# A change to a kernel

A Trainium2 kernel in raw Bass. Each change is traced through the code before it is run; then its result is given, and at the end why.

## The inputs

From the reference program:

~~~python
kernel_name = 'mk_hybrid_d1_jaxref_r8_972ff3'
~~~

The reference program's inputs, by name, type and shape:

~~~text
L0_attn_a_query: float32 [4, 512, 128]
L0_attn_a_W_qkv: float32 [384, 128]
L0_attn_a_b_qkv: float32 [384]
L0_attn_a_W_out: float32 [128, 128]
L0_attn_a_b_out: float32 [128]
L0_attn_a_weight_q: float32 [16, 3, 8]
L0_attn_a_weight_v: float32 [16, 3, 8]
L0_attn_b_Wq: float32 [128, 128]
L0_attn_b_bq: float32 [128]
L0_attn_b_Wk: float32 [128, 128]
L0_attn_b_bk: float32 [128]
L0_attn_b_Wv: float32 [128, 128]
L0_attn_b_bv: float32 [128]
L0_attn_b_Wo: float32 [128, 128]
L0_attn_b_bo: float32 [128]
L0_attn_b_Ws: float32 [16, 128]
L0_attn_b_bs: float32 [16]
L0_ffn_Wg: float32 [128, 8]
L0_ffn_W1: float32 [8, 128, 256]
L0_ffn_W2: float32 [8, 256, 128]
~~~

## The kernel

This version passes the check below. Parts that the changes do not touch are left out, as marked.

~~~python
from contextlib import ExitStack
import concourse.bass as bass
from concourse import mybir
F32 = mybir.dt.float32
F16 = mybir.dt.float16
BF16 = mybir.dt.bfloat16
ALU = mybir.AluOpType
ACT = mybir.ActivationFunctionType
AX_X = mybir.AxisListType.X
P = 128
B, L, D = 4, 512, 128
T = L // P
H, DH = 16, 8
GROUPS, HG = 4, 4
E, HID = 8, 256
HALVES = HID // P
N_GLOBAL = 64
K_TOP = L // 4
ROUNDS = K_TOP // 8
SLOT = 32
LN_EPS = 1e-5
SCALE = float(1.0 / (DH ** 0.5))
KW = L + N_GLOBAL + K_TOP
KG0, KS0 = L, L + N_GLOBAL
TAKEN = -3.0e38
OFF = -1.0e30
SHIFT = 24
LOCAL, GLOBAL, TOP = range(3)
BANDS = [(0, 16, 0), (16, 32, 1), (32, 64, 2), (64, 128, None)]
UNITS_Q = HG * (T + 2)
UNITS = HG * T + HG + HG // 2
ROWS = T + 2
LEAD = 8
PT_RING = 8
SCORE_RING = 3
PART = DH + 1
NG = B * GROUPS
class Steps:
    def __init__(self, eng, sem):
        self.eng, self.sem, self.n = eng, sem, 0
    def link(self, ins):
        self.n += 1
        ins.then_inc(self.sem, 1)
        self.eng.wait_ge(self.sem, self.n)
def key_range(t):
    return max(t - 1, 0), min(t + 1, T - 1) + 1
def q_unit(w):
    if w < HG * T:
        return divmod(w, T)
    k, i = divmod(w - HG * T, HG)
    return i, T + 1 - k
def scored(u):
    return min(NG * UNITS_Q, UNITS_Q + LEAD + (u + 1) * UNITS_Q // UNITS)
def scored_beside(g, u):
    return range(scored(g * UNITS + u - 1), scored(g * UNITS + u))
def row_unit(u):
    return min(u // HG, T + 1), u - HG * min(u // HG, T + 1)
def row_of(unit):
    g, u = divmod(unit, UNITS)
    return g * ROWS + min(u // HG, T + 1)
QK_AT, NORM_AT, KV_AT, AGAIN_AT = 0, 9, 13, 20
PAIR = 2
ROWS_SEL = PAIR * SLOT
SCORES_AT = (2, 3)
FIRST_ROUNDS = {(2, 4): 1, (2, 5): 1, (2, 6): 2, (3, 0): 2, (3, 1): 2, (3, 2): 2, (3, 3): 2, (3, 4): 1, (3, 5): 2, (3, 6): 1}
FIRST_SCORES = {(3, 4): range(0, 3), (3, 5): range(3, 6), (3, 6): range(6, 9), (3, 7): range(9, 12)}
ZERO_AT = {(0, 3): (1, 0), (0, 4): (1, 1), (0, 7): (1, 2), (1, 0): (1, 3), (1, 3): (2, 0), (1, 4): (2, 1), (1, 7): (2, 2),
           (2, 0): (2, 3), (2, 4): (0, 0), (2, 6): (0, 1), (2, 7): (0, 2), (3, 0): (0, 3)}
MORE_ROUNDS = {(g, u) for g in range(5) for u in range(1, 22, 3)} - {(4, 13), (4, 16), (4, 19)}
WAVE = 3
JT = WAVE * T
NT = (2 * JT * P + E * (P - 1)) // P
REGION = JT * P
SLOTS = E * REGION + P
ROW_W = D + 16
UNUSED = 4096
IN_RING, Y_RING = 8, 4
READ = 4
DENSE = (B - WAVE) * E
TILES_AHEAD = (3, 2, 3, 3)
TILES_BESIDE = (5, 5, 5, 5, 0, 0, 0, 0)
SUM_AT = {6: (0, 1), 7: (2,)}
GATE_PARTS = 6
TAILS = {(4, 16): (0, 0), (5, 16): (0, 1), (6, 16): (0, 2), (7, 16): (0, 3),
         (8, 16): (1, 0), (9, 16): (1, 1), (10, 16): (1, 2), (11, 16): (1, 3),
         (12, 16): (2, 0), (12, 18): (2, 1), (13, 7): (2, 2), (13, 16): (2, 3)}
NORMS = {(6, 6): 0, (10, 6): 1, (13, 5): 2}
EXPS = {(7, 18): 0, (11, 18): 1, (13, 18): 2}
GATES = {(7, 19): (0, 0), (7, 21): (0, 1), (8, 1): (0, 2), (8, 3): (0, 3), (8, 5): (0, 4), (8, 6): (0, 5),
         (11, 19): (1, 0), (11, 21): (1, 1), (12, 1): (1, 2), (12, 3): (1, 3), (12, 5): (1, 4), (12, 6): (1, 5),
         (13, 19): (2, 0), (13, 21): (2, 1), (14, 1): (2, 2), (14, 3): (2, 3), (14, 5): (2, 4), (14, 6): (2, 5)}
ROUTES = {(8, 7): 0, (12, 7): 1, (14, 6): 2}
SLOTS_AT = {(8, 8): 0, (12, 8): 1, (14, 7): 2}
TABLE_STEPS = {(14, 11): 0, (14, 14): 1, (14, 17): 2}
SCATTERS = {9: (0, range(0, 4)), 10: (0, range(4, 8)), 13: (1, range(0, 8)), 14: (2, range(0, 8))}
SEL_GROUP, SEL_AT, POS_AT = 5, 7, 11
# ... lines 97 to 117 left out
def tiles_ahead(k):
    first = sum(TILES_AHEAD[:k])
    return range(first, first + TILES_AHEAD[k])
def tiles_beside(m, half):
    first = sum(TILES_AHEAD) + sum(TILES_BESIDE[:m])
    middle, last = first + (TILES_BESIDE[m] + 1) // 2, first + TILES_BESIDE[m]
    return range(first, middle) if half == 0 else range(middle, last)
def down_bank(m):
    return 2 if m < DENSE // 2 or m % 2 == 0 else 3
def slot_count(slot):
    return len(range(slot, NT, Y_RING))
def build(nc, x, w_qv, w_out, haar, haar_inv, chan, rows, w_gate, w1, w2, w_qkv, w_s, w_o,
          ident, band_q, band_k, tri, iota, tie, kshift, out):
    ctx = ExitStack()
    with ctx:
        def sb(name, shape, dt=F32):
            return ctx.enter_context(nc.sbuf_tensor(name, shape, dt))
        def sem(name):
            return ctx.enter_context(nc.semaphore(name))
        WQV = sb("WQV", [P, 2 * D])
        WOUT = sb("WOUT", [P, D])
        HAAR = sb("HAAR", [P, P])
        HINV = sb("HINV", [P, P])
        CHAN = sb("CHAN", [P, 10])
        ROW = sb("ROW", [P, 5 * D])
        WG = sb("WG", [P, E])
# ... lines 144 to 146 left out
        WQKV = sb("WQKV", [P, 3 * D])
        WS = sb("WS", [P, SLOT])
        WO = sb("WO", [P, D])
        IDENT = sb("IDENT", [P, P])
        BANDQ = sb("BANDQ", [P, 3 * P])
        BANDK = sb("BANDK", [P, 2, P], BF16)
        POS = sb("POS", [P, T, P])
# ... lines 154 to 156 left out
        IDB = sb("IDB", [P, P], BF16)
        IDH = sb("IDH", [P, P], F16)
        TRI = sb("TRI", [P, 2, P], BF16)
        IOTA = sb("IOTA", [P, P], BF16)
        TIE = sb("TIE", [P, E, E])
        KSH = sb("KSH", [P, 3])
        WPROD = sb("WPROD", [P, 3])
        BQV = sb("BQV", [P, 2])
        HALF = sb("HALF", [P, T])
        ZERO = sb("ZERO", [P, 1])
        X = sb("X", [P, B * T, D])
        XNT_ALL = sb("XNT_ALL", [P, B * L])
        COMB = sb("COMB", [P, B * T, E])
        QKV = sb("QKV", [P, B * T, 3 * D])
        VG = sb("VG", [P, B, D])
        STAT = {n: sb(f"STAT_{n}", [P, T, 6]) for n in "agct"}
        MV = {n: sb(f"MV_{n}", [P, T, 2]) for n in "agct"}
        VE = {n: sb(f"VE_{n}", [P, T]) for n in "agct"}
        RSTD = {n: sb(f"RSTD_{n}", [P, T]) for n in "agct"}
        XN = {n: sb(f"XN_{n}", [P, T, D]) for n in "agct"}
        XB = [sb(f"XB{n}", [P, T, D]) for n in range(2)]
        HXT = sb("HXT", [P, L])
        QS = sb("QS", [P, L])
        VS = sb("VS", [P, L])
        PR = sb("PR", [P, L])
        CS = sb("CS", [P, L])
        GM = sb("GM", [P, T])
        GL = sb("GL", [P, T, E])
        GE = sb("GE", [P, T, E])
        GP = sb("GP", [P, T, E])
        GT = sb("GT", [P, T, E, E])
        GQ = sb("GQ", [P, T, E, E])
        GR = sb("GR", [P, T, E])
        SC = sb("SC", [P, L])
        SW = sb("SW", [P, L])
        M8 = sb("M8", [P, 8])
        SEL = sb("SEL", [P, T, P], BF16)
        QST = [sb(f"QST{n}", [P, T, H, SLOT], F16) for n in range(2)]
        KST = [sb(f"KST{n}", [P, T, H, SLOT], F16) for n in range(2)]
        V32 = [sb(f"V32{n}", [P, T, H, SLOT]) for n in range(2)]
        VR = sb("VR", [P, T, H, DH])
        V3 = [sb(f"V3{n}", [P, T, H, 3, DH], BF16) for n in range(2)]
        VGZ = [sb(f"VGZ{n}", [P, H, SLOT]) for n in range(2)]
        OH = [sb(f"OH{n}", [P, HG, T, P], BF16) for n in range(2)]
        QT1 = [sb(f"QT1{n}", [P, L], F16) for n in range(2)]
        QT2 = [sb(f"QT2{n}", [P, L], F16) for n in range(2)]
        KALL = [sb(f"KALL{n}", [P, KW], F16) for n in range(2)]
        KZ_LATER = [[sb(f"KZ{n}{i}", [P, L]) for i in range(HG)] for n in "BC"]
        KZ = [[r[:, :].bitcast(F16) for r in (QS, VS, PR, HXT)],
              *([r[:, :].bitcast(F16) for r in later] for later in KZ_LATER)]
        VSEL = [sb(f"VSEL{n}", [P, HG, SLOT]) for n in range(3)]
        JUNK = [XN[n][:, :, :].rearrange("p t d -> p (t d)") for n in "ac"]
        PT = [sb(f"PT{n}", [P, L]) for n in range(PT_RING)]
        RELU = PT[0:4]
        HID_T = [PT[4:6], PT[6:8]]
        OS = sb("OS", [P, L])
        RD = sb("RD", [P, T * HG, 3])
        NRM = sb("NRM", [P, T * HG, 3, DH])
        AT = sb("AT", [P, T, D])
        ATT = CS
        U32 = mybir.dt.uint32
        MSK = sb("MSK", [P, JT, E], BF16)
        IDX = sb("IDX", [P, 2, JT], U32)
        IDY = sb("IDY", [P, Y_RING], U32)
        PIDX = sb("PIDX", [P, 1])
        EBASE = sb("EBASE", [P, E])
        K128 = sb("K128", [P, JT])
        TILEI = sb("TILEI", [P, NT])
        TABLE = sb("TABLE", [P, NT], mybir.dt.int32)
        small = XN["g"][:, :, :].rearrange("p t d -> p (t d)")
        GW, GK, GS = (small[:, n * T * E:(n + 1) * T * E].rearrange("p (t e) -> p t e", t=T) for n in range(3))
        NTE, FIRST, LAST, COUNT = (small[:, P + n * E:P + (n + 1) * E] for n in range(4))
        TE, TS = (small[:, 2 * P + n * NT:2 * P + (n + 1) * NT] for n in range(2))
        QKV_A, QKV_B = (QKV[:, lo:hi, :].rearrange("p n c -> p (n c)") for lo, hi in ((0, JT), (JT, B * T)))
        XROW = QKV_A[:, 0:2 * JT * ROW_W].rearrange("p (k j c) -> p k j c", k=2, j=JT)
        QKV_A = QKV_A[:, 2 * JT * ROW_W:]
        YST = [QKV_A[:, n * D:(n + 1) * D] for n in range(Y_RING)]
        XTS = [QKV_B[:, IN_RING * ROW_W + n * P:IN_RING * ROW_W + (n + 1) * P] for n in range(2)]
        TR = [QKV_A[:, Y_RING * P + n * HID:Y_RING * P + (n + 1) * HID] for n in range(2)]
        XT_IN = [QKV_B[:, n * ROW_W:(n + 1) * ROW_W] for n in range(IN_RING)]
        OH_FREE = [oh[:].rearrange("p h t q -> p (h t q)").bitcast(F32) for oh in OH]
        TH = [OH_FREE[0][:, n * HID:(n + 1) * HID] for n in range(2)]
        WST = [*KZ_LATER[0], *KZ_LATER[1]]
        YB = [[r.rearrange("p (t d) -> p t d", t=T) for r in pair]
              for pair in ((QS[:, :], VS[:, :]), (PR[:, :], HXT[:, :]), (OH_FREE[1][:, 0:L], OH_FREE[1][:, L:2 * L]))]
        XS = nc.dram_tensor("xs", [SLOTS, ROW_W], F32)
        YT = nc.dram_tensor("yt", [2 * JT * P, D], F32)
        BANK = [ctx.enter_context(nc.psum_tensor(f"BANK{n}", [P, 512], F32)) for n in range(8)]
        UP_BANK, DOWN_BANK = BANK[0:2], BANK[2:4]
        A_BANK, C_BANK = BANK[4:7], BANK[7]
        OUT_BANK = BANK[0]
        P2_BANK = BANK[1:4]
        P1_BANK = BANK[4:7]
        MISC = BANK[7]
        T_BANK, U_BANK, D_BANK = BANK[4], BANK[5:7], BANK[3]
# ... lines 252 to 263 left out
        S = {n: sem(n) for n in names}
        F = [{n: sem(f"ffn{f}_{n}") for n in ("up", "relu", "square", "square_act", "down", "acc")}
             for f in range(2)]
        TILE_IN = [S[f"tile_in{n}"] for n in range(IN_RING)]
        Y_OUT = [S[f"y_out{n}"] for n in range(Y_RING)]
        Y_IN = [S["y_in0"], S["y_in1"], S["y_in2"]]
        KEYS_IN = [S["keys_in0"], S["keys_in1"]]
        TOP_KEYS_IN = [S["top_keys_in0"], S["top_keys_in1"]]
        USES = shared_bank_uses()
        def spread_done(g):
            return 16 * HG * (g // 2 + 1)
        def full(*use):
            return USES[use] + 1
        def free(*use):
            return USES[use]
        def seq(b):
            return slice(b * T, (b + 1) * T)
        def cols(b, t=None):
            return slice(b * L, (b + 1) * L) if t is None else slice(b * L + t * P, b * L + (t + 1) * P)
        def c_bank(c, t):
            return C_BANK if c < B - 1 else BANK[3 if t % 2 == 0 else 0]
        def t_norm(b, t):
            return XROW[:, 0, b * T + t, 0:D] if b < WAVE else XN["t"][:, t, :]
        def c_norm(c):
            return XN["c"] if c < B - 1 else XN["t"]
        def score_bank(w):
            return BANK[6] if w == 0 else BANK[1]
        def sel_columns(w):
            return slice(w * ROWS_SEL, (w + 1) * ROWS_SEL)
        def heads(x):
            return x.rearrange("p t (h d) -> p t h d", h=H)
# ... lines 295 to 314 left out
            def spread(g, lo, hi, done):
                for i in range(HG):
                    r = slice(32 * i, 32 * i + 32)
                    sp.dma_start(KZ[g % 3][i][r, lo:hi], KALL[g % 2][r, lo:hi]).then_inc(done, 16)
# ... lines 319 to 344 left out
            def store(b):
                sp.dma_start(out[:, seq(b), :], X[:, seq(b), :]).then_inc(S["stored"], 16)
# ... lines 347 to 360 left out
        def _(pool):
            steps = Steps(pool, S["pool_step"])
            link = steps.link
            def rstd(n, b):
                pool.wait_ge(S[n + "_mv"], b + 1)
                link(nc.gpsimd.tensor_scalar(VE[n][:, :], MV[n][:, :, 1], LN_EPS, None, ALU.add))
                nc.gpsimd.tensor_tensor(RSTD[n][:, :], VE[n][:, :], HALF[:, :], ALU.pow).then_inc(S[n + "_rstd"], 1)
            def with_bias(b, row):
                bias = ROW[:, row * D:(row + 1) * D].unsqueeze(1).to_broadcast([P, T, D])
                return nc.gpsimd.tensor_tensor(XB[b % 2][:, :, :], X[:, seq(b), :], bias, ALU.add)
# ... lines 371 to 404 left out
            def onehot(g):
                if g >= 2:
                    pool.wait_ge(S["misc_full"], full("kv", g - 2))
                for i in range(HG):
                    c = g // GROUPS * SLOT + g % GROUPS * HG + i
                    for t in range(T):
                        last = nc.gpsimd.tensor_scalar(OH[g % 2][:, i, t, :], IOTA[:, :], POS[:, t, c:c + 1], None, ALU.is_equal)
                last.then_inc(S["onehot"], 1)
            def attended(g):
                pool.wait_ge(S["misc_free"], free("norm", g) + 1)
                link(nc.gpsimd.tensor_tensor(SUM2[:, :, :], NRM[:, :, 0, :], NRM[:, :, 1, :], ALU.add))
                c = g % GROUPS * HG * DH
                o = AT[:, :, c:c + HG * DH].rearrange("p t (i d) -> p t i d", i=HG)
                two = SUM2[:, :, :].rearrange("p (t i) d -> p t i d", t=T)
                third = NRM[:, :, 2, :].rearrange("p (t i) d -> p t i d", t=T)
                nc.gpsimd.tensor_tensor(o, two, third, ALU.add).then_inc(S["att_done"], 1)
            def scatter(b, n):
                j, k = b * T + n // 2, n % 2
                if n == 0:
                    pool.wait_ge(S["zeroed"], 16)
                    pool.wait_ge(S["r_idx"], b + 1)
                    pool.wait_ge(S["g_twice"], b + 1)
                nc.gpsimd.indirect_dma_start(
                    XS[:, :], bass.IndirectOffsetOnAxis(ap=IDX[:, k, j:j + 1], axis=0), XROW[:, k, j, :], None,
                    bounds_check=SLOTS - 1, oob_is_err=False).then_inc(S["scattered"], 16)
            def tile_out(n):
                slot = n % Y_RING
                pool.wait_ge(S["tile_y"], n + 1)
                nc.gpsimd.indirect_dma_start(
                    YT[:, :], bass.IndirectOffsetOnAxis(ap=IDY[:, slot:slot + 1], axis=0), YST[slot], None,
                    bounds_check=2 * JT * P - 1, oob_is_err=False).then_inc(Y_OUT[slot], 16)
# ... lines 436 to 452 left out
            pool.wait_ge(S["rest_in"], 160)
            nc.gpsimd.tensor_copy(BANDK[:, :, :], BANDK32[:, :].rearrange("p (s i) -> p s i", s=2))
            nc.gpsimd.tensor_copy(TRI[:, :, :], TRI32[:, :].rearrange("p (s i) -> p s i", s=2))
            nc.gpsimd.tensor_copy(IOTA[:, :], IOTA32[:, :])
            nc.gpsimd.tensor_copy(IDB[:, :], IDENT[:, :])
            nc.gpsimd.tensor_copy(IDH[:, :], IDENT[:, :]).then_inc(S["consts_ready"], 1)
            pool.wait_ge(S["consts_ready"], 1)
# ... lines 460 to 506 left out
        def _(act):
# ... lines 508 to 528 left out
            def c_step(s, c):
                if s == 2:
                    act.wait_ge(S["c_t"], c + 1)
                    bank = C_BANK if c < B - 1 else BANK[0]
                    nc.scalar.copy(XNT_ALL[:, cols(c)], bank[:, :]).then_inc(S["c_t_s"], 1)
            def scores_out(w):
                act.wait_ge(S["sel_score"], w + 1)
                if w:
                    act.wait_ge(S["sel_t"], w)
                nc.scalar.activation(SC[0:ROWS_SEL, :], score_bank(w)[0:ROWS_SEL, :], ACT.Identity,
                                     bias=CHAN[0:ROWS_SEL, 8:9]).then_inc(S["sel_score_s"], 1)
            def tail(b, k):
                if k == 0:
                    act.wait_ge(S["misc_full"], full("tail", b, 0))
                    nc.scalar.activation(ATT[:, :], MISC[:, :], ACT.Copy, scale=1.0 / 3.0).then_inc(S["misc_free"], 1)
                elif k == 2:
                    act.wait_ge(S["misc_full"], full("tail", b, 2))
                    nc.scalar.copy(XNT_ALL[:, cols(b)], MISC[:, :]).then_inc(S["misc_free"], 1)
                    if b < WAVE:
                        j = slice(b * T, (b + 1) * T)
                        nc.scalar.copy(XROW[:, 1, j, 0:D], XROW[:, 0, j, 0:D]).then_inc(S["g_twice"], 1)
            def t_exp(b):
                act.wait_ge(S["misc_free"], free("tail", b, 3) + 1)
                nc.scalar.activation(GE[:, :, :], GL[:, :, :], ACT.Exp).then_inc(S["t_exp"], 1)
# ... lines 553 to 572 left out
            def zero(dst):
                n = dst.shape[1]
                return nc.scalar.copy(dst, ZERO[:, 0:1].to_broadcast([P, n]))
# ... lines 576 to 591 left out
            def queries_qk(g):
                act.wait_ge(S["misc_full"], full("qk", g))
                nc.scalar.copy(QT1[g % 2][:, :], MISC16[:, 0:L])
            def local_keys_qk(g):
                if g >= 2:
                    act.wait_ge(KEYS_IN[g % 2], spread_done(g - 2))
                nc.scalar.activation(KALL[g % 2][:, 0:L], MISC16[:, L:2 * L], ACT.Identity, bias=KSH[:, LOCAL:LOCAL + 1])
            def global_keys_qk(g):
                nc.scalar.activation(KALL[g % 2][:, KG0:KS0], MISC16[:, L:L + N_GLOBAL], ACT.Identity,
                                     bias=KSH[:, GLOBAL:GLOBAL + 1]).then_inc(S["misc_free"], 1)
# ... lines 602 to 623 left out
            def transposed_again(g):
                act.wait_ge(S["misc_full"], full("again", g))
                nc.scalar.copy(QT2[g % 2][:, :], MISC16[:, 0:L]).then_inc(S["misc_free"], 1)
            def probability(g, u):
                r, n = row_unit(u)
                u += g * UNITS
                act.wait_ge(S["p2_done"], u + 1)
                if u >= PT_RING:
                    act.wait_ge(S["pv_done"], row_of(u - PT_RING) + 1)
                lo, hi = key_range(r) if r < T else (0, T)
                w = (hi - lo) * P
                nc.scalar.activation(PT[u % PT_RING][:, 0:w], P2_BANK[u % SCORE_RING][:, 0:w], ACT.Exp,
                                     scale=SCALE).then_inc(S["exp_done"], 1)
            def outputs(g):
                act.wait_ge(S["pv_done"], (g + 1) * ROWS)
                if g:
                    act.wait_ge(S["misc_full"], full("norm", g - 1))
                nc.scalar.copy(OS[:, :], OUT_BANK[:, :]).then_inc(S["out_s"], 1)
            def stack_first_parts(b):
                q, k = heads(QKV[:, seq(b), 0:D]), heads(QKV[:, seq(b), D:2 * D])
                nc.scalar.copy(QST[b % 2][:, :, :, 0:DH], q)
                nc.scalar.copy(KST[b % 2][:, :, :, 0:DH], k)
                nc.scalar.copy(QST[b % 2][:, :, :, DH:2 * DH], q)
                nc.scalar.copy(KST[b % 2][:, :, :, 2 * DH:3 * DH], k).then_inc(S["stack_hi"], 1)
            def value_first_parts(b):
                act.wait_ge(S["pv_done"], (b - 1) * GROUPS * ROWS)
                v = heads(QKV[:, seq(b), 2 * D:3 * D])
                nc.scalar.copy(V32[b % 2][:, :, :, 0:DH], v)
                nc.scalar.copy(V3[b % 2][:, :, :, 0, :], v).then_inc(S["value_hi"], 1)
# ... lines 653 to 678 left out
            def tile_copy(n):
                act.wait_ge(S["tile_t"], n + 1)
                nc.scalar.copy(XTS[n % 2], T_BANK[:, 0:P]).then_inc(S["tile_xt"], 1)
            def tile_hidden(n):
                act.wait_ge(S["tile_up"], n + 1)
                nc.scalar.activation(TR[n % 2], U_BANK[n % 2][:, 0:HID], ACT.Relu).then_inc(S["tile_relu"], 1)
                if n >= 2:
                    act.wait_ge(S["tile_down"], n - 1)
                act.wait_ge(S["tile_relu"], n + 1)
                nc.scalar.activation(TH[n % 2], TR[n % 2], ACT.Square).then_inc(S["tile_sq"], 1)
            def tile_step(i):
                if i + 1 < NT:
                    tile_hidden(i + 1)
                if i + 3 < NT:
                    tile_copy(i + 3)
# ... lines 694 to 726 left out
        def _(dve):
            steps = Steps(dve, S["dve_step"])
            link = steps.link
            def stats(n, b):
                for t in range(T):
                    last = nc.vector.bn_stats(STAT[n][:, t, :], X[:, b * T + t, :])
                link(last)
                for t in range(T):
                    last = nc.vector.bn_aggr(MV[n][:, t, :], STAT[n][:, t, :])
                last.then_inc(S[n + "_mv"], 1)
            def normalize(n, b, to=None):
                dve.wait_ge(S[n + "_rstd"], b + 1)
                to = to or XN[n]
                for t in range(T):
                    dst = t_norm(b, t) if n == "t" else to[:, t, :]
                    last = nc.vector.tensor_scalar(dst, X[:, b * T + t, :], MV[n][:, t, 0:1],
                                                   RSTD[n][:, t:t + 1], ALU.subtract, ALU.mult)
                last.then_inc(S[n + "_xn"], 1)
            def gate_differences(logits, done):
                link(nc.vector.reduce_max(GM[:, :], logits, AX_X))
                nc.vector.tensor_tensor(GL[:, :, :], logits, GM[:, :].unsqueeze(2).to_broadcast([P, T, E]),
                                        ALU.subtract).then_inc(done, 1)
            def weights(dst):
                return nc.vector.tensor_tensor(dst, GL[:, :, :], GM[:, :].unsqueeze(2).to_broadcast([P, T, E]), ALU.mult)
# ... lines 751 to 785 left out
            def gate(n, b):
                for part in range(GATE_PARTS):
                    gate_part(n, b, part)
# ... lines 789 to 826 left out
            def routing_constants():
                dve.wait_ge(S["rest_in"], 160)
                scratch = GT[:, :, :, :].rearrange("p t e f -> p (t e f)")[:, 0:P]
                nc.vector.tensor_scalar(EBASE[:, :], IOTA32[:, 0:E], float(REGION), -float(REGION + 1), ALU.mult, ALU.add)
                nc.vector.tensor_scalar(K128[:, :], IOTA32[:, 0:JT], float(P), -float(P), ALU.mult, ALU.add)
                nc.vector.tensor_scalar(TILEI[:, :], IOTA32[:, 0:NT], -1.0, None, ALU.add)
                link(nc.vector.tensor_tensor(scratch, IDENT[:, :], IOTA32[:, :], ALU.mult))
                link(nc.vector.reduce_sum(PIDX[:, :], scratch, AX_X))
                link(nc.vector.tensor_scalar(PIDX[:, :], PIDX[:, :], -float(P + 1 + UNUSED), None, ALU.add))
            def row_numbers():
                dve.wait_ge(S["stack"], WAVE)
                dve.wait_ge(S["stack_v"], WAVE)
                link(nc.vector.tensor_scalar(XROW[:, :, :, D + 1], IOTA[:, 0:2 * JT].rearrange("p (k j) -> p k j", k=2),
                                             float(P), PIDX[:, 0:1], ALU.mult, ALU.add))
            def tile_y(n):
                slot, row = n % Y_RING, XT_IN[n % IN_RING]
                dve.wait_ge(S["tile_down"], n + 1)
                if n >= Y_RING:
                    dve.wait_ge(Y_OUT[slot], 16 * (n // Y_RING))
                nc.vector.tensor_scalar(IDY[:, slot:slot + 1], row[:, D + 1:D + 2], float(UNUSED), None, ALU.add)
                nc.vector.tensor_scalar(YST[slot], D_BANK[:, 0:D], row[:, D:D + 1], None, ALU.mult).then_inc(S["tile_y"], 1)
            def add_experts(b):
                dve.wait_ge(Y_IN[b], 32)
                x = X[:, seq(b), :]
                link(nc.vector.tensor_tensor(x, x, YB[b][0], ALU.add))
                nc.vector.tensor_tensor(x, x, YB[b][1], ALU.add).then_inc(S["x_sum"], 1)
# ... lines 853 to 877 left out
            def c_step(s, c):
                if s == 0:
                    dve.wait_ge(F[0]["acc"], (c + 1) * E)
                    stats("c", c)
                elif s == 1:
                    normalize("c", c, c_norm(c))
                elif 3 <= s < 3 + T:
                    t = s - 3
                    dve.wait_ge(S["c_qkv"], c * (T + 1) + (t + 1))
                    nc.vector.tensor_tensor(QKV[:, c * T + t, :], c_bank(c, t)[:, 0:3 * D], ROW[:, D:4 * D],
                                            ALU.add).then_inc(S["c_stored"], 1)
                elif s == 3 + T:
                    dve.wait_ge(S["c_qkv"], (c + 1) * (T + 1))
                    nc.vector.tensor_tensor(VG[64:128, c, :], c_bank(c, T)[64:128, 0:D], ROW[64:128, 3 * D:4 * D],
                                            ALU.add).then_inc(S["c_stored"], 1)
# ... lines 893 to 923 left out
            def rounds(w, halves):
                sc, sw, m8 = SC[0:ROWS_SEL, :], SW[0:ROWS_SEL, :], M8[0:ROWS_SEL, :]
                for n in range(taken[w], taken[w] + halves):
                    if n == 0:
                        dve.wait_ge(S["sel_score_s"], w + 1)
                    src = sc if n < 2 else sw
                    if n % 2 == 0:
                        link(nc.vector.max(m8, src))
                    else:
                        link(nc.vector.match_replace(out=sw, in_to_replace=m8, in_values=src, imm_value=TAKEN))
                taken[w] += halves
            def mask(w):
                assert taken[w] == 2 * ROUNDS
                nc.vector.tensor_scalar(SC[0:ROWS_SEL, :], SW[0:ROWS_SEL, :], TAKEN, None, ALU.is_equal).then_inc(S["sel_mask"], 1)
            def marks(bank):
                return nc.vector.tensor_copy(SEL[:, :, 0:ROWS_SEL], bank[:, 0:T * ROWS_SEL].rearrange("p (t s) -> p t s", t=T))
            def places(w, bank):
                return nc.vector.tensor_tensor(POS[:, :, sel_columns(w)], bank[:, 0:T * ROWS_SEL].rearrange("p (t s) -> p t s", t=T),
                                               SEL[:, :, 0:ROWS_SEL], ALU.mult)
            def gathered_kv(g):
                dve.wait_ge(S["misc_full"], full("kv", g))
                if g >= 2:
                    dve.wait_ge(TOP_KEYS_IN[g % 2], spread_done(g - 2))
                nc.vector.tensor_scalar(KALL[g % 2][:, KS0:KW], MISC[:, 0:K_TOP], KSH[:, TOP:TOP + 1], None, ALU.add)
                nc.vector.reduce_sum(VSEL[g % 3][:, :, PART:PART + DH],
                                     MISC[:, K_TOP:K_TOP + HG * 3 * DH].rearrange("p (i s d) -> p i d s", i=HG, s=3),
                                     AX_X).then_inc(S["misc_free"], 1)
# ... lines 951 to 971 left out
            def divide(g):
                dve.wait_ge(S["misc_full"], full("norm", g))
                if g:
                    dve.wait_ge(S["att_done"], g)
                v = MISC[:, :].rearrange("p (n c) -> p n c", c=SLOT)[:, :, 0:3 * PART]
                v = v.rearrange("p n (k c) -> p n k c", k=3)
                link(nc.vector.reciprocal(RD[:, :, :], v[:, :, :, DH]))
                nc.vector.tensor_tensor(NRM[:, :, :, :], v[:, :, :, 0:DH],
                                        RD[:, :, :].unsqueeze(3).to_broadcast([P, T * HG, 3, DH]),
                                        ALU.mult).then_inc(S["misc_free"], 1)
            def maxima(units):
                for v in units:
                    g, w = divmod(v, UNITS_Q)
                    maximum(g, w)
# ... lines 986 to 999 left out
            def first_before(b, e):
                if b + 1 < B:
                    a_step(e, b + 1)
                    if e == E - 1:
                        dve.wait_ge(S["g_comb"], b + 2)
                if b:
                    c_step(e, b - 1)
            def first_after(b, e):
                if b + 2 < B and e == 5:
                    stats("a", b + 2)
                if b + 2 < B and e == 6:
                    normalize("a", b + 2)
                if (b, e) == (0, 5):
                    routing_constants()
                rounds(0, 2 * FIRST_ROUNDS.get((b, e), 0))
                maxima(FIRST_SCORES.get((b, e), ()))
                if (b, e) == (B - 1, E - 2):
                    mask(0)
            ffn(0, first_before, first_after)
            c_step(0, B - 1)
            dve.wait_ge(S["sel_t"], 1)
            marks(BANK[1]).then_inc(S["sel_t_s"], 1)
            maxima(range(12, 14))
            dve.wait_ge(S["sel_pos"], 1)
            places(0, BANK[2]).then_inc(S["sel_done"], 1)
            dve.wait_ge(S["sel_done"], 1)
            dve.wait_ge(S["consts_ready"], 1)
# ... lines 1027 to 1082 left out
            for m in range(DENSE):
# ... lines 1084 to 1096 left out
                for t in range(T):
                    xt = X[:, (B - 1) * T + t, :]
                    last = nc.vector.scalar_tensor_tensor(out=xt, in0=BANK[down_bank(m)][:, t * P:(t + 1) * P],
                                                          scalar=COMB[:, (B - 1) * T + t, m:m + 1], in1=xt,
                                                          op0=ALU.mult, op1=ALU.add)
# ... lines 1102 to 1105 left out
        def _(pe):
            mm = nc.tensor.matmul
            def transposes(dst, src):
                for t in range(T):
                    last = nc.tensor.transpose(dst[:, t * P:(t + 1) * P], src[:, t, :], IDENT[:, :])
                return last
            def gating(dst, b):
                for t in range(T):
                    last = mm(dst[:, t * E:(t + 1) * E], XNT_ALL[:, cols(b, t)], WG[:, :], start=True, stop=True)
                return last
            def a_step(s, a):
                if s == 0:
                    pe.wait_ge(S["a_xn"], a + 1)
                    pe.wait_ge(S["g_sub"], a)
                    for t in range(T):
                        last = mm(A_BANK[0][:, t * P:(t + 1) * P], XN["a"][:, t, :], HAAR[:, :], start=True, stop=True)
                    last.then_inc(S["a_haar"], 1)
                elif s == 1:
                    pe.wait_ge(S["a_haar_s"], a + 1)
                    for n in range(2):
                        mm(A_BANK[1 + n][:, :], WQV[:, n * D:(n + 1) * D], HXT[:, :], start=True, stop=True).then_inc(S["a_qv"], 1)
                elif s == 2:
                    pe.wait_ge(S["a_prod"], a + 1)
                    for t in range(T):
                        last = mm(A_BANK[0][:, t * P:(t + 1) * P], PR[:, t * P:(t + 1) * P], WOUT[:, :], start=True, stop=True)
                    last.then_inc(S["a_coef"], 1)
                elif s == 3:
                    pe.wait_ge(S["a_coef_s"], a + 1)
                    mm(A_BANK[1][:, :], HINV[:, :], CS[:, :], start=True, stop=True).then_inc(S["a_back"], 1)
                elif s == 5:
                    pe.wait_ge(S["g_xn"], a + 1)
# ... lines 1137 to 1142 left out
            def c_step(s, c):
                if s == 2:
                    pe.wait_ge(S["c_xn"], c + 1)
                    if c == B - 2:
                        pe.wait_ge(S["misc_free"], free("qk", 0) + 1)
                    if c < B - 1:
                        pe.wait_ge(S["c_stored"], c * (T + 1))
                    else:
                        pe.wait_ge(F[0]["relu"], B * E * HALVES)
                    transposes(C_BANK if c < B - 1 else BANK[0], c_norm(c)).then_inc(S["c_t"], 1)
                elif 3 <= s <= 3 + T:
                    t = s - 3
                    pe.wait_ge(S["c_t_s"], c + 1)
                    if c < B - 1:
                        pe.wait_ge(S["c_stored"], c * (T + 1) + t)
                    elif t >= 2:
                        pe.wait_ge(S["c_stored"], c * (T + 1) + t - 1)
                    if t < T:
                        last = mm(c_bank(c, t)[:, 0:3 * D], XNT_ALL[:, cols(c, t)], WQKV[:, :], start=True, stop=True)
                    else:
                        last = mm(c_bank(c, T)[64:128, 0:D], XNT_ALL[:, c * L:c * L + N_GLOBAL], WQKV[:, 2 * D:3 * D],
                                  start=True, stop=True)
                    last.then_inc(S["c_qkv"], 1)
            def tail(b, k):
# ... lines 1167 to 1170 left out
                elif k == 1:
                    for t in range(T):
                        last = mm(MISC[:, t * P:(t + 1) * P], ATT[:, t * P:(t + 1) * P], WO[:, :], start=True, stop=True)
                elif k == 2:
                    pe.wait_ge(S["t_xn"], b + 1)
# ... lines 1176 to 1180 left out
            def route(b):
                j0 = b * T
                pe.wait_ge(S["r_mask"], b + 1)
                pe.wait_ge(S["misc_free"], free("route", b))
                for t in range(T):
                    for j in range(j0 + t, -1, -1):
                        last = mm(MISC[:, t * E:(t + 1) * E], TRI[:, 0 if j == j0 + t else 1, :], MSK[:, j, :],
                                  start=(j == j0 + t), stop=(j == 0))
                if b == WAVE - 1:
                    for j in range(JT):
                        last = mm(MISC[:, T * E:T * E + E], TRI[:, 1, :], MSK[:, j, :], start=(j == 0), stop=(j == JT - 1))
                last.then_inc(S["misc_full"], 1)
            def tile_turn(n):
                pe.wait_ge(TILE_IN[n % IN_RING], 32 * (n // IN_RING + 1))
                if n:
                    pe.wait_ge(S["tile_xt"], n)
                nc.tensor.transpose(T_BANK[:, 0:P], XT_IN[n % IN_RING][:, 0:D], IDENT[:, :]).then_inc(S["tile_t"], 1)
            def tile_up(n):
                pe.wait_ge(S["tile_xt"], n + 1)
                if n >= 2:
                    pe.wait_ge(S["tile_relu"], n - 1)
                for hh in range(HALVES):
                    last = mm(U_BANK[n % 2][:, hh * P:(hh + 1) * P], WST[n % IN_RING][:, hh * P:(hh + 1) * P], XTS[n % 2],
                              start=True, stop=True)
                last.then_inc(S["tile_up"], 1)
            def tile_down(n):
                pe.wait_ge(S["tile_sq"], n + 1)
                if n:
                    pe.wait_ge(S["tile_y"], n)
                for hh in range(HALVES):
                    last = mm(D_BANK[:, 0:D], TH[n % 2][:, hh * P:(hh + 1) * P],
                              WST[n % IN_RING][:, HID + hh * D:HID + (hh + 1) * D], start=(hh == 0), stop=(hh == HALVES - 1))
                last.then_inc(S["tile_down"], 1)
            def tile_step(i):
                if i + 2 < NT:
                    tile_up(i + 2)
                if i + 3 < NT:
                    tile_turn(i + 3)
                tile_down(i)
            def transpose_stack(dst, src, g):
                c = g % GROUPS * HG
                for t in range(T):
                    last = nc.tensor.transpose(dst[:, t * P:(t + 1) * P], src[:, t, c:c + HG, :].rearrange("p h c -> p (h c)"),
                                               IDH[:, :])
                return last
            def transpose_qk(g):
                pe.wait_ge(S["stack"], g // GROUPS + 1)
                pe.wait_ge(S["misc_free"], free("qk", g))
                transpose_stack(MISC16[:, 0:L], QST[g // GROUPS % 2], g)
                transpose_stack(MISC16[:, L:2 * L], KST[g // GROUPS % 2], g).then_inc(S["misc_full"], 1)
            def ffn(f, beside, next_batch):
                s = F[f]
                def up(n):
                    b, e = divmod(n, E)
                    for hh in range(HALVES):
                        u = n * HALVES + hh
                        if n:
                            pe.wait_ge(s["relu"], u - 1)
                        mm(UP_BANK[hh][:, :], W1[:, e, hh * P:(hh + 1) * P], XNT_ALL[:, cols(b)],
                           start=True, stop=True).then_inc(s["up"], 1)
                next_batch(0)
                up(0)
                for n in range(B * E):
                    b, e = divmod(n, E)
                    if n + 1 < B * E:
                        if e == E - 1:
                            next_batch(b + 1)
                        up(n + 1)
                    pe.wait_ge(s["square"], n + 1)
                    pe.wait_ge(s["square_act"], n + 1)
                    if n >= 2:
                        pe.wait_ge(s["acc"], n - 1)
                    for t in range(T):
                        for hh in range(HALVES):
                            last = mm(DOWN_BANK[n % 2][:, t * P:(t + 1) * P], HID_T[n % 2][hh][:, t * P:(t + 1) * P],
                                      W2[:, e, hh, :], start=(hh == 0), stop=(hh == HALVES - 1))
                    last.then_inc(s["down"], 1)
                    beside(b, e)
            def keep_busy(bank, n):
                for _ in range(n):
                    mm(bank[:, :], QST[1][:, 0, 0:4, :].rearrange("p h c -> p (h c)"),
                       QST[1][:, 1, :, :].rearrange("p h c -> p (h c)"), start=True, stop=True)
            def transpose_again(g):
                pe.wait_ge(S["max_done"], (g + 1) * UNITS_Q)
                pe.wait_ge(S["misc_free"], free("again", g))
                transpose_stack(MISC16[:, 0:L], QST[g // GROUPS % 2], g).then_inc(S["misc_full"], 1)
            def gather_kv(g):
                pe.wait_ge(S["stack_v"], g // GROUPS + 1)
                if g == 0:
                    pe.wait_ge(S["onehot_dve"], 1)
                else:
                    pe.wait_ge(S["onehot"], g)
                pe.wait_ge(S["misc_free"], free("kv", g))
                par, c = g // GROUPS % 2, g % GROUPS * HG
                for t in range(T):
                    for i in range(HG):
                        mm(MISC[32 * i:32 * i + 32, 0:K_TOP], KST[par][:, t, c + i, :], OH[g % 2][:, i, t, :],
                           start=(t == 0), stop=(t == T - 1))
                for i in range(HG):
                    for t in range(T):
                        last = mm(MISC[:, K_TOP + i * 24:K_TOP + (i + 1) * 24], OH[g % 2][:, i, t, :],
                                  V3[par][:, t, c + i, :, :].rearrange("p s d -> p (s d)"), start=(t == 0), stop=(t == T - 1))
                last.then_inc(S["misc_full"], 1)
            def p1(g, w):
                i, t = q_unit(w)
                v = g * UNITS_Q + w
                if v >= SCORE_RING:
                    pe.wait_ge(S["max_done"], v - SCORE_RING + 1)
                bank = P1_BANK[v % SCORE_RING]
                q, k = QT1[g % 2], KZ[g % 3][i]
                if t < T:
                    if w == 0:
                        pe.wait_ge(S["misc_free"], free("qk", g) + 1)
                        pe.wait_ge(KEYS_IN[g % 2], spread_done(g))
                    lo, hi = key_range(t)
                    last = mm(bank[:, 0:(hi - lo) * P], q[:, t * P:(t + 1) * P], k[:, lo * P:hi * P], start=True, stop=True)
                else:
                    if w == HG * T + HG:
                        pe.wait_ge(TOP_KEYS_IN[g % 2], spread_done(g))
                    first, n = (KS0, K_TOP) if t == T else (KG0, N_GLOBAL)
                    for s in range(T):
                        last = mm(bank[:, s * n:(s + 1) * n], q[:, s * P:(s + 1) * P], k[:, first:first + n], start=True, stop=True)
                last.then_inc(S["p1_done"], 1)
            def p2(g, r, n):
                u = g * UNITS + r * HG + n
                bank = P2_BANK[u % SCORE_RING]
                if u >= SCORE_RING:
                    pe.wait_ge(S["exp_done"], u - SCORE_RING + 1)
                if r < T:
                    lo, hi = key_range(r)
                    first = True
                    for side, q in ((0, r - 1), (1, r + 1)):
                        if lo <= q < hi:
                            mm(bank[:, (q - lo) * P:(q - lo + 1) * P], IDB[:, :], BANDK[:, side, :],
                               start=first, stop=False, skip_group_check=True)
                            first = False
                    last = mm(bank[:, 0:(hi - lo) * P], KZ[g % 3][n][:, r * P:(r + 1) * P], QT2[g % 2][:, lo * P:hi * P],
                              start=False, stop=True, skip_group_check=True)
                elif r == T:
                    last = mm(bank[:, :], KZ[g % 3][n][:, KS0:KW], QT2[g % 2][:, :], start=True, stop=True)
                else:
                    for a in range(2):
                        last = mm(bank[64 * a:64 * a + 64, :], KZ[g % 3][2 * n + a][:, KG0:KS0], QT2[g % 2][:, :],
                                  start=True, stop=True)
                last.then_inc(S["p2_done"], 1)
            def pv(g, r):
                count = HG // 2 if r == T + 1 else HG
                u = g * UNITS + r * HG
                pe.wait_ge(S["exp_done"], u + count)
                if r == 0 and g:
                    pe.wait_ge(S["out_s"], g)
                par = g // GROUPS % 2
                for n in range(HG):
                    h = g % GROUPS * HG + n
                    out_n = OUT_BANK[32 * n:32 * n + 32, :]
                    if r < T:
                        pt = PT[(u + n) % PT_RING]
                        lo, hi = key_range(r)
                        last = mm(out_n[:, lo * P:hi * P], V32[par][:, r, h, :], pt[:, 0:(hi - lo) * P],
                                  start=(r == 0), stop=False, skip_group_check=True)
                    elif r == T:
                        last = mm(out_n, VSEL[g % 3][:, n, :], PT[(u + n) % PT_RING][:, :],
                                  start=False, stop=False, skip_group_check=True)
                    else:
                        last = mm(out_n, VGZ[par][:, h, :], PT[(u + n // 2) % PT_RING][:, :],
                                  start=False, stop=True, skip_group_check=True)
                last.then_inc(S["pv_done"], 1)
            def norm(g):
                pe.wait_ge(S["out_s"], g + 1)
                pe.wait_ge(S["misc_free"], free("norm", g))
                for t in range(T):
                    last = nc.tensor.transpose(MISC[:, t * P:(t + 1) * P], OS[:, t * P:(t + 1) * P], IDENT[:, :])
                last.then_inc(S["misc_full"], 1)
            def sel_scores(w):
                for s in range(PAIR):
                    last = mm(score_bank(w)[SLOT * s:SLOT * (s + 1), :], WS[:, :], XNT_ALL[:, cols(PAIR * w + s)], start=True, stop=True)
                last.then_inc(S["sel_score"], 1)
            def sel_marks(bank):
                for t in range(T):
                    last = nc.tensor.transpose(bank[:, t * ROWS_SEL:(t + 1) * ROWS_SEL], SC[0:ROWS_SEL, t * P:(t + 1) * P],
                                               IDENT[0:ROWS_SEL, 0:ROWS_SEL])
                return last
            def sel_places(bank):
                for t in range(T):
                    for s in range(t + 1):
                        last = mm(bank[:, t * ROWS_SEL:(t + 1) * ROWS_SEL], TRI[:, 0 if s == t else 1, :], SEL[:, s, 0:ROWS_SEL],
                                  start=(s == 0), stop=(s == t))
                return last
            pe.wait_ge(S["act_zero1"], 1)
            keep_busy(DOWN_BANK[1], 8)
            pe.wait_ge(S["first_in"], 16 * 9)
            for s in range(7):
                a_step(s, 0)
                keep_busy(DOWN_BANK[1], {0: 5, 1: 10, 2: 4, 3: 16, 5: 3}.get(s, 0))
            pe.wait_ge(S["rest_in"], 160)
            def first_beside(b, e):
                if b + 1 < B:
                    a_step(e, b + 1)
                if b:
                    c_step(e, b - 1)
                if (b, e) == SCORES_AT:
                    pe.wait_ge(S["c_t_s"], PAIR)
                    pe.wait_ge(S["a_qv_s"], 2 * B)
                    sel_scores(0)
                if (b, e) == (B - 1, 0):
                    pe.wait_ge(S["c_stored"], (B - 2) * (T + 1))
                    transpose_qk(0)
                if (b, e) in FIRST_SCORES:
                    if b == B - 1:
                        pe.wait_ge(S["g_sub"], B)
                    for w in FIRST_SCORES[b, e]:
                        p1(0, w)
            def normalized(b):
                pe.wait_ge(S["g_t_s"], b + 1)
            ffn(0, first_beside, normalized)
            pe.wait_ge(S["c_stored"], (B - 1) * (T + 1))
            transpose_qk(1)
            pe.wait_ge(S["sel_mask"], 1)
            pe.wait_ge(F[0]["relu"], B * E * HALVES)
            sel_marks(BANK[1]).then_inc(S["sel_t"], 1)
            for w in range(12, 14):
                p1(0, w)
            pe.wait_ge(S["sel_t_s"], 1)
            pe.wait_ge(S["consts_ready"], 1)
            pe.wait_ge(F[0]["acc"], B * E)
            sel_places(BANK[2]).then_inc(S["sel_pos"], 1)
            for w in range(14, 16):
                p1(0, w)
            gather_kv(0)
            c_step(2, B - 1)
            for w in range(16, 19):
                p1(0, w)
            for s in range(3, 5):
                c_step(s, B - 1)
            p1(0, 19)
            for s in range(5, 4 + T):
                c_step(s, B - 1)
            sel_scores(1)
            for w in range(20, UNITS_Q):
                p1(0, w)
            transpose_again(0)
            for w in range(LEAD):
                p1(1, w)
            gather_kv(1)
            pe.wait_ge(S["sel_score_s"], 2)
            pe.wait_ge(S["sel_done"], 1)
            pe.wait_ge(S["c_stored"], B * (T + 1))
            for g in range(NG):
                for u in range(UNITS):
                    r, n = row_unit(u)
                    if u == 0:
                        pe.wait_ge(S["misc_free"], free("again", g) + 1)
                    p2(g, r, n)
                    for v in scored_beside(g, u):
                        p1(*divmod(v, UNITS_Q))
                    if n == 1 and r:
                        pv(g, r - 1)
                    elif n == 1 and g:
                        pv(g - 1, T + 1)
                    if u == QK_AT and g + 2 < NG:
                        transpose_qk(g + 2)
                    if (g, u) == (SEL_GROUP, SEL_AT):
                        pe.wait_ge(S["sel_mask"], 2)
                        pe.wait_ge(S["misc_free"], free("sel"))
                        sel_marks(MISC).then_inc(S["misc_full"], 1)
                    if u == NORM_AT and g:
                        norm(g - 1)
                    if (g, u) in ROUTES:
                        route(ROUTES[g, u])
                    if (g, u) == (SEL_GROUP, POS_AT):
                        pe.wait_ge(S["misc_free"], free("pos"))
                        sel_places(MISC).then_inc(S["misc_full"], 1)
                    if u == KV_AT and g + 2 < NG:
                        gather_kv(g + 2)
                    if (g, u) in TAILS:
                        tail(*TAILS[g, u])
                    if u == AGAIN_AT and g + 1 < NG:
                        transpose_again(g + 1)
            pv(NG - 1, T + 1)
            tile_turn(0)
            tile_up(0)
            norm(NG - 1)
            s = F[1]
            def up(m):
                for hh in range(HALVES):
                    u = m * HALVES + hh
                    if m:
                        pe.wait_ge(s["relu"], u - 1)
                    mm(UP_BANK[hh][:, :], W1[:, m, hh * P:(hh + 1) * P], XNT_ALL[:, cols(B - 1)],
                       start=True, stop=True).then_inc(s["up"], 1)
            tile_turn(1)
            tile_up(1)
            tile_turn(2)
            for k in range(4):
                for i in tiles_ahead(k):
                    tile_step(i)
                if k < 3:
                    tail(B - 1, k)
            pe.wait_ge(S["misc_free"], free("tail", B - 1, 2) + 1)
            up(0)
            tail(B - 1, 3)
            for m in range(DENSE):
                if m + 1 < DENSE:
                    up(m + 1)
                for i in tiles_beside(m, 0):
                    tile_step(i)
                pe.wait_ge(s["square"], m + 1)
                pe.wait_ge(s["square_act"], m + 1)
                if m == DENSE // 2:
                    pe.wait_ge(S["tile_y"], NT)
                if m:
                    pe.wait_ge(s["acc"], m if m <= DENSE // 2 else m - 1)
                for t in range(T):
                    for hh in range(HALVES):
                        last = mm(BANK[down_bank(m)][:, t * P:(t + 1) * P], HID_T[m % 2][hh][:, t * P:(t + 1) * P],
                                  W2[:, m, hh, :], start=(hh == 0), stop=(hh == HALVES - 1))
                last.then_inc(s["down"], 1)
                for i in tiles_beside(m, 1):
                    tile_step(i)
def kernel(**inputs):
    import numpy as np
    import concourse.bacc as bacc
    from concourse.bass_utils import run_bass_kernel_spmd
    a = {n: np.asarray(v) for n, v in inputs.items()}
    A, M, W = "L0_attn_a_", "L0_attn_b_", "L0_ffn_"
    f32 = np.float32
    def per_channel(w):
        return w.transpose(0, 2, 1).reshape(D, -1)
# ... lines 1509 to 1550 left out
    args = {n: nc.dram_tensor(n, v.shape, mybir.dt.from_np(v.dtype), kind="ExternalInput").ap()
            for n, v in arrays.items()}
    out = nc.dram_tensor("out", (B * L, D), F32, kind="ExternalOutput").ap()
# ... lines 1554 to 1558 left out
~~~

## The check

Each version is built for the chip and then run in the instruction-level simulator with its race detector on. The run must end, and the outputs must be finite and agree with the reference within bounds. A version can fail by a data race, a semaphore race, a deadlock, NaN or inf, wrong values, a read of memory that it has not written, or a refusal by the build. The simulator fills memory that was never written with NaN and refuses most reads of bytes that still belong to an earlier tile. The race detector takes semaphore waits and drains, with what follows from them, as order. Queue order serves between TensorE's matmuls and transposes, except in the row-tile case below; on another engine it does not order a compute instruction's write after an earlier compute instruction's read, whatever the distance. It also counts as data races, when nothing orders them, two engines on one PSUM bank and 32-partition quadrant, reads included; two matmuls from different row tiles of one tiling mode into one bank and quadrant; and two Pool instructions in which different Q7 cores both read or both write the same 16 partitions, the cores being counted from each operand's start partition. A wait on an engine's compute instruction covers its earlier compute instructions. Most reads of SBUF or PSUM bytes last written under another tensor's name are refused, padding included.

## Change 1, to the kernel above

~~~diff
--- before.py
+++ after.py
@@ -1260,6 +1260,9 @@
                 for _ in range(n):
                     mm(bank[:, :], QST[1][:, 0, 0:4, :].rearrange("p h c -> p (h c)"),
                        QST[1][:, 1, :, :].rearrange("p h c -> p (h c)"), start=True, stop=True)
+            def keep_warm(n):
+                for _ in range(n):
+                    mm(BANK[3][:, 0:2 * P], IDB[:, :], BANDK[:, :, :], start=True, stop=True)
             def transpose_again(g):
                 pe.wait_ge(S["max_done"], (g + 1) * UNITS_Q)
                 pe.wait_ge(S["misc_free"], free("again", g))
@@ -1406,6 +1409,7 @@
             sel_places(BANK[2]).then_inc(S["sel_pos"], 1)
             for w in range(14, 16):
                 p1(0, w)
+            keep_warm(20)
             gather_kv(0)
             c_step(2, B - 1)
             for w in range(16, 19):
@@ -1418,6 +1422,7 @@
             sel_scores(1)
             for w in range(20, UNITS_Q):
                 p1(0, w)
+            keep_warm(8)
             transpose_again(0)
             for w in range(LEAD):
                 p1(1, w)
~~~

### Trace

1. Hunk 1 defines `keep_warm(n)`: n matmuls into `BANK[3][:, 0:2 * P]`, stationary `IDB`, moving `BANDK`, `start=True, stop=True`, no wait and no increment. Hunk 2 calls `keep_warm(20)` between `p1(0, 15)` and `gather_kv(0)`. Hunk 3 calls `keep_warm(8)` between `p1(0, 23)` and `transpose_again(0)`.

2. Are the operands legal? `IDB` is [128, 128] bf16 and `BANDK` is [128, 2, 128] bf16, 256 contiguous moving columns. The output is 256 fp32 = 1024 bytes, inside one 2 KiB bank. `p2` already pairs `IDB` with `BANDK[:, side, :]`. The moving pattern has three dims and the output two, while other calls flatten with `rearrange`; the element counts agree at 256. Nothing printed refuses it, and the Trainium skill does not say that the dims must match.

3. Are the operands written? Pool copies `BANDK` and `IDB`, then `IDH` with `then_inc(S["consts_ready"], 1)`. TensorE passes `pe.wait_ge(S["consts_ready"], 1)` before `sel_places(BANK[2])`, ahead of both calls, and a wait on a compute instruction covers that engine's earlier compute instructions. No later printed line writes either buffer.

4. Who holds BANK[3] at `keep_warm(20)`? It is `DOWN_BANK[1]`; ffn(0) uses it for odd n, the last being n = 31. `pe.wait_ge(F[0]["acc"], B * E)` waits for 32 just before `sel_places`, so all accumulations have been counted. The line that increments `acc` is left out; its use in the DVE `c_step` (`(c + 1) * E`) matches one count per expert. `marks` reads BANK[1], `places` BANK[2], and p1 writes BANK[4:7]. No other reader of BANK[3] is printed here.

5. What follows the first burst? `c_bank(3, 0)` is BANK[3], written by `c_step(3, 3)` with `start=True` over columns 0:384. The order between two TensorE writes is queue order, all with full 128-row tiles. By the Trainium skill's PSUM page, such a start clears the bank's bits and overwrites, so the burst's 256 columns leave nothing in what DVE reads.

6. Who holds BANK[3] at `keep_warm(8)`? For c = 3: t = 0, 2, 4 go to BANK[3], t = 1, 3 to BANK[0]. The t = 4 matmul writes `[64:128, 0:D]`, and the DVE reads it after `c_qkv` reaches 20, raising `c_stored` to 20. The t = 4 matmul itself waits `c_stored` ≥ 15 + 4 − 1 = 18, which retires the reads of t = 0 and 2, but not of t = 4. The explicit `pe.wait_ge(S["c_stored"], B * (T + 1))`, 20, stands after `gather_kv(1)`, later than the burst. Does anything order the burst behind that read?

7. Between them are `sel_scores(1)` and p1(0, 20..23). p1 waits `max_done` ≥ v − 2: 18 for w = 20, 21 for w = 23. The last means that maximum 20 is done. If the DVE issues its s = 7 step before maximum 20, the wait covers the read. That order is in the left-out DVE lines 1027 to 1082, so it is not shown directly.

8. The printed TensorE order is p1 16..18, c 3..4, p1 19, c 5..7, p1 20..23. A DVE stream following it reads t = 4 before maximum 20, whose p1 is issued only after the t = 4 matmul. Had the DVE put its c steps after maximum 20, the burst would overwrite quadrants 2 and 3 under the reader. The later explicit wait does not settle it: the `sel_done` ≥ 1 wait beside it is redundant too, since `places(0, BANK[2])` precedes the later maxima. The question stays open on unseen lines, with the consumer order favouring closure.

9. What comes after the second burst? `p2` cycles BANK[1:4]; its first matmul in a bank has `start=True`, so bits left by the burst are cleared. `transpose_again` and `gather_kv` use MISC, BANK[7], outside the burst.

10. Can a hang or semaphore fault arise? The added matmuls carry neither waits nor increments, so every count stays as it was; they only delay the queue.

11. Weighing: the riskiest access is the second burst over BANK[3] against the DVE read of `c_bank(3, T)`. It rests on `pe.wait_ge(S["max_done"], v - SCORE_RING + 1)` at v = 23, given a DVE order that mirrors TensorE's. The forecast is a narrow pass, with a bank race the alternative.

Verdict before the run: it passes the check (chance of passing: 56 in 100).

### Result

The version passed the check.

## Why change 1 passed

A near version failed with a data race:

~~~text
RaceCondition: Single-core race (core 0)
READ(QST1) without proper synchronization with prior op WRITE(QST1) which is Pool instruction #61, but this READ is only synchronized with Pool instructions through #60.
Prior Instruction I-904 :  PL TensorCopy wait:S[c_stored]>=10 out=[dt.float16@QST1_set:[[2048, 128], [32, 64], [1, 8]]] in=[dt.float32@QKV_set+1536:[[6144, 128], [384, 4], [1, 128]]] 
Current Instruction I-6620 :  PE Matmult out=[dt.float32@BANK3_set:[[512, 128], [1, 512]]] in=[dt.float16@QST1_set+512:[[2048, 128], [1, 512]], dt.float16@QST1_set:[[2048, 128], [1, 128]]] start_tensor_calc=True stop_tensor_calc=True tile_size=(128, 128) tile_position=(0, 0) 
~~~

From that version to this one:

~~~diff
--- before.py
+++ after.py
@@ -1261,4 +1261,7 @@
                     mm(bank[:, :], QST[1][:, 0, 0:4, :].rearrange("p h c -> p (h c)"),
                        QST[1][:, 1, :, :].rearrange("p h c -> p (h c)"), start=True, stop=True)
+            def keep_warm(n):
+                for _ in range(n):
+                    mm(BANK[3][:, 0:2 * P], IDB[:, :], BANDK[:, :, :], start=True, stop=True)
             def transpose_again(g):
                 pe.wait_ge(S["max_done"], (g + 1) * UNITS_Q)
@@ -1407,5 +1410,5 @@
             for w in range(14, 16):
                 p1(0, w)
-            keep_busy(BANK[3], 12)
+            keep_warm(20)
             gather_kv(0)
             c_step(2, B - 1)
@@ -1420,5 +1423,5 @@
             for w in range(20, UNITS_Q):
                 p1(0, w)
-            keep_busy(BANK[3], 5)
+            keep_warm(8)
             transpose_again(0)
             for w in range(LEAD):
~~~

The easiest place to break was the operands of the filler matmuls, which have no wait of their own. `keep_warm` reads `IDB` and `BANDK`. Pool writes both before `nc.gpsimd.tensor_copy(IDH[:, :], IDENT[:, :]).then_inc(S["consts_ready"], 1)`, and TensorE passes `pe.wait_ge(S["consts_ready"], 1)` before `sel_places(BANK[2])`, so before both bursts. By the check's rule, a wait on a compute instruction covers its engine's earlier compute instructions. No printed line rewrites either buffer.

The near version put `keep_busy(BANK[3], 12)` and `keep_busy(BANK[3], 5)` in these places. They read `QST[1]`. The message shows I-6620 reading QST1 and writing BANK3, while Pool's I-904, released by `S[c_stored]>=10`, writes QST1 from `QKV_set+1536`. That offset is 4 × 384, batch 1. TensorE was synchronized with Pool only through #60, and the write is #61. Which of the two calls I-6620 belongs to is not named; likely the first. The opening `keep_busy` calls stand in both versions; the first is issued before the `first_in` wait, the others after it, between the `a_step(s, 0)` calls.

The deciding rule is the check's, confirmed by the message: a read needs a wait or an explicit drain that covers its producer.

On a chip. No chip run of this version is shown, and a pass in the simulator leaves that open.

The trace in hindsight. The forecast was right. Step 3 decided it: both operands are covered by the `consts_ready` wait ahead of the bursts. No step that the forecast rests on is found false, but the counterfactual in step 8 is too wide: the t = 4 matmul waits `c_stored` ≥ 18 before p1 20 is issued, so only the DVE's s = 6 and s = 7 steps could come after maximum 20, and putting all its c steps there would deadlock. Recounted: 32 accumulations, 15 + 4 − 1 = 18, `max_done` 21 for w = 23, and c steps 5 to 7 all hold. Steps 4, 7 and 8 rested partly on left-out lines: the `acc` increment and the DVE order around `c_step(7, 3)`. Step 11 ranked the bank race first, with step 8 leaving it open; the pass settles that doubt, and step 2's doubt over operand dims, for the checker only. The near version's race was on SBUF operands, the place step 3 had closed.

To carry over. When filler matmuls are added for warmth, check who last writes each operand and that a TensorE wait already passed covers that write; here early constants qualified and a buffer still being filled did not.
